# A change to a kernel

A Trainium2 kernel in raw Bass. Each change is traced through the code before it is run; then its result is given, and at the end why.

## The inputs

From the reference program:

~~~python
kernel_name = 'mk_decoder_preln_d1_seqx_r4_e1fce4'
~~~

The reference program's inputs, by name, type and shape:

~~~text
x: float32 [16, 128, 512]
ctx_512: float32 [16, 128, 128]
L0_attn_Wq: float32 [512, 512]
L0_attn_bq: float32 [512]
L0_attn_Wk: float32 [512, 512]
L0_attn_bk: float32 [512]
L0_attn_Wv: float32 [512, 512]
L0_attn_bv: float32 [512]
L0_attn_Wo: float32 [512, 512]
L0_attn_bo: float32 [512]
L0_xattn_Wq: float32 [512, 512]
L0_xattn_Wkv_expand: float32 [1024, 128]
L0_xattn_Wout: float32 [512, 512]
L0_ffn_gate_kernel: float32 [512, 32]
L0_ffn_gate_proj: float32 [32, 512, 192]
L0_ffn_up_proj: float32 [32, 512, 192]
L0_ffn_down_proj: float32 [32, 192, 512]
~~~

## The kernel

This version passes the check below. Parts that the changes do not touch are left out, as marked.

~~~python
from contextlib import ExitStack
import concourse.bass as bass
from concourse import mybir
ALU = mybir.AluOpType
ACT = mybir.ActivationFunctionType
AX_X = mybir.AxisListType.X
F32 = mybir.dt.float32
BF16 = mybir.dt.bfloat16
U32 = mybir.dt.uint32
I32 = mybir.dt.int32
P = 128
SEQS, TOK, D = 16, 128, 512
HEADS, HD = 16, 32
KC = D // P
EXPERTS, TOP_K, MID = 32, 8, 192
TOKENS = SEQS * TOK
TILE = 256
SUBS = TILE // P
LIST_ROWS = EXPERTS * TOKENS + TILE
MOE_TILES = (TOKENS * TOP_K // TILE + EXPERTS - 1 + 1) // 2 * 2
DUMP = TILE
INV_SQRT_HD = float(HD) ** -0.5
EPS = 1e-5
ROUTE_LINKS = 14
def after(eng, sem, count):
    if isinstance(count, int) and count <= 0:
        return
    eng.wait_ge(sem, count)
def apart(eng):
    eng.nop(nofuse=True)
def build(nc, x, ctxT, w_attn, w_kv, w_gate, w_gu, w_dn, biases, ident, identb, rope, causal,
          upper, onesb, iota_e, list_rows0, iota_p, list_fill, out):
    with ExitStack() as ctx:
        def sb(name, shape, dt=F32):
            return ctx.enter_context(nc.sbuf_tensor(name, shape, dt))
        def sem(name):
            return ctx.enter_context(nc.semaphore(name))
        h_dram = nc.dram_tensor("h_rows", (TOKENS + DUMP, D), F32, kind="Internal").ap()
        list_dram = nc.dram_tensor("expert_lists", (LIST_ROWS, 2), U32, kind="Internal").ap()
        tab_dram = nc.dram_tensor("tile_table", (P, 2), I32, kind="Internal").ap()
        S = ctx.enter_context(nc.psum_tensor("scores_ps", [P, 4, 512], F32))
        T = [ctx.enter_context(nc.psum_tensor(f"t{n}_ps", [P, 512], F32)) for n in range(2)]
        A = ctx.enter_context(nc.psum_tensor("a_ps", [P, 512], F32))
        B = ctx.enter_context(nc.psum_tensor("b_ps", [P, 512], F32))
        ident_sb = sb("ident_sb", [P, P])
# ... lines 46 to 84 left out
        top_v = sb("top_v", [P, TOP_K])
# ... lines 86 to 88 left out
        top_r = sb("top_r", [P, 1])
# ... lines 90 to 96 left out
        rec = sb("rec", [P, TOP_K, 2], U32)
        tok_f = sb("tok_f", [P, 1])
        def sems(names):
            return {n: sem(n) for n in names.split()}
        g = sems("consts_in w_self_in w_rest_in zeroed dump_out half_set cum_zero "
# ... lines 102 to 112 left out
        m = sems("cum_mm tab_link tab_out tab_in w0_in w1_in l0_in l1_in g0_in g1_in xT_mm xT_act xT_dve "
                 "gu_mm silu_done inter_done dn_mm y_act y_dve added")
        steps = [
            -1, 0, 1, 2]
        LOOP = (3, SEQS - 1)
        tail = [SEQS - 1, SEQS, SEQS + 1]
        def run_steps(eng, step):
            for i in steps:
                step(i, i >= 0, i >= 1, i >= 2, True)
            with eng.Fori(*LOOP) as i:
                step(i, True, True, True, True)
            for i in tail:
                step(i, i < SEQS, i <= SEQS, True, False)
        with ExitStack() as wctx:
            def wsb(name, shape, dt=F32):
                return wctx.enter_context(nc.sbuf_tensor(name, shape, dt))
# ... lines 129 to 133 left out
            def _(sp):
                for dst, src in ((ident_sb, ident), (identb_sb, identb), (rope_sb, rope), (causal_sb, causal),
                                 (upper_sb, upper), (onesb_sb, onesb), (iota_e_sb, iota_e),
                                 (rows0_sb, list_rows0), (iota_p_sb, iota_p), (bias_sb, biases)):
                    sp.dma_start(dst[:], src).then_inc(g["consts_in"], 16)
                def step(i, own, cross, route, ahead):
                    if ahead:
                        after(sp, xn_done["s"], i + 1)
                        after(sp, g["resid_done"], i + 1)
                        sp.dma_start(x_in[:], x[i + 1] if isinstance(i, int)
                                     else x[bass.ds(i + 1, 1)].rearrange("a t d -> (a t) d")
                                     ).then_inc(g["x_in_s"], 16)
                    if isinstance(i, int) and i == -1:
                        for n in range(3):
                            sp.dma_start(w_sb[:, n], w_attn[:, n]).then_inc(g["w_self_in"], 16)
                        for n in range(3, 6):
                            sp.dma_start(w_sb[:, n], w_attn[:, n]).then_inc(g["w_rest_in"], 16)
                        sp.dma_start(w_kv_sb[:], w_kv).then_inc(g["w_rest_in"], 16)
                        sp.dma_start(w_gate_sb[:], w_gate).then_inc(g["w_rest_in"], 16)
                        sp.dma_start(list_dram.rearrange("(a b) c -> a (b c)", a=P),
                                     list_fill).then_inc(g["dump_out"], 16)
                        sp.wait_ge(g["zeroed"], 1)
                        for t in (h_dram, out):
                            sp.dma_start(t[TOKENS:].rearrange("(p s) d -> p (s d)", p=P),
                                         zeros_sb[:]).then_inc(g["dump_out"], 16)
                    if own:
                        after(sp, g["vx_mm"], i)
                        sp.dma_start(ctx_in[:], ctxT[i] if isinstance(i, int)
                                     else ctxT[bass.ds(i, 1)].rearrange("a t d -> (a t) d")
                                     ).then_inc(g["ctx_in_s"], 16)
                    if cross:
                        rows = slice((i - 1) * P, i * P) if isinstance(i, int) else bass.ds((i - 1) * P, P)
                        sp.wait_ge(g["x2_done"], i)
                        sp.dma_start(out[rows, :], x2[:]).then_inc(g["x2_out"], 16)
                        sp.wait_ge(xn_done["h"], i)
                        sp.dma_start(h_dram[rows, :], xn["h"][:]).then_inc(g["h_out"], 16)
                run_steps(sp, step)
            @block.tensor
            def _(pe):
                def transposes(dst, src, done):
                    for c in range(KC):
                        mm = nc.tensor.transpose(dst[:, c * P:(c + 1) * P], src[:, c * P:(c + 1) * P], ident_sb[:])
                    mm.then_inc(done, 1)
                def project(dst, lhsT, w, done):
                    for c in range(KC):
                        mm = nc.tensor.matmul(dst[:], lhsT[:, c], w[:, c], start=(c == 0), stop=(c == KC - 1))
                    mm.then_inc(done, 1)
# ... lines 181 to 305 left out
            def _(act):
                def exps(c, j):
                    after(act, pT_tr[c], 4 * j)
                    after(act, rinv_done[c], j)
                    act.wait_ge(nmax_done[c], j + 1)
                    for r in range(4):
                        for k in range(KC):
                            n = 4 * r + k
                            nc.scalar.activation(probs[c][:, n], S[:, r, k * TOK:(k + 1) * TOK], ACT.Exp,
                                                 bias=nmax[c][:, n:n + 1],
                                                 accum_out=rsum[c][:, n:n + 1]).then_inc(exp_done[c], 1)
                def pT_half(c, j):
                    after(act, pv_mm[c], j)
                    for r in (0, 2):
                        act.wait_ge(pT_tr[c], 4 * j + r + 1)
                        nc.scalar.copy(pT[c][:, 4 * r:4 * r + 4].rearrange("p h t -> p (h t)"), T[0][:]
                                       ).then_inc(pT_act[c], 1)
                def oT_copy(c, j, src):
                    act.wait_ge(oT_tr[c], j + 1)
                    after(act, wo_mm[c], j)
                    nc.scalar.copy(oT[c][:].rearrange("p k t -> p (k t)"), src[:]).then_inc(oT_done[c], 1)
                def step(i, own, cross, route, ahead):
                    if own:
                        exps("s", i)
                    if route:
                        act.wait_ge(g["lmax_done"], i - 1)
                        after(act, g["route_link"], ROUTE_LINKS * (i - 3) + 2)
                        nc.scalar.activation(gate_e[:], T[1][:, 0:EXPERTS], ACT.Exp, bias=lmax[:]
                                             ).then_inc(g["ex_done"], 1)
                    if own:
                        pT_half("s", i)
                        oT_copy("s", i, B)
                    if cross:
                        exps("x", i - 1)
                        pT_half("x", i - 1)
                    if ahead:
                        act.wait_ge(g["qT_tr"], i + 2)
                        after(act, scores_mm["s"], i + 1)
                        nc.scalar.mul(qT["s"][:].rearrange("p k t -> p (k t)"), A[:], INV_SQRT_HD
                                      ).then_inc(qT_done["s"], 1)
                    if cross:
                        oT_copy("x", i - 1, T[1])
                run_steps(act, step)
            @block.vector
            def _(dve):
                def flat(t):
                    return t[:].rearrange("p k t -> p (k t)")
# ... lines 353 to 366 left out
                def invert_sums(c, j):
                    dve.wait_ge(exp_done[c], HEADS * (j + 1))
                    nc.vector.reciprocal(rinv[c][:], rsum[c][:]).then_inc(rinv_done[c], 1)
# ... lines 370 to 384 left out
                def link(j, n, ins):
                    ins.then_inc(g["route_link"], 1)
                    dve.wait_ge(g["route_link"], ROUTE_LINKS * j + n)
# ... lines 388 to 390 left out
                def step(i, own, cross, route, ahead):
# ... lines 392 to 420 left out
                    if route:
# ... lines 422 to 430 left out
                        link(j, 5, nc.vector.tensor_scalar(rec[:].bitcast(F32)[:, :, 1], top_v[:], top_r[:], None,
                                                           ALU.mult))
# ... lines 433 to 439 left out
                    if own:
                        dve.wait_ge(wo_mm["s"], i + 1)
                        dve.wait_ge(g["resid_done"], i + 1)
                        after(dve, g["held_done"], i)
                        nc.vector.tensor_tensor(x1[:], A[:], resid[:], ALU.add).then_inc(g["x1_done"], 1)
                        dve.wait_ge(g["x1_done"], i + 1)
                        norm_stats("x", i, x1)
# ... lines 447 to 509 left out
            def _(pool):
                nc.gpsimd.memset(half_sb[:], -0.5).then_inc(g["half_set"], 1)
                pool.wait_ge(g["half_set"], 1)
                pool.wait_ge(g["consts_in"], 16 * 10)
                nc.gpsimd.tensor_copy(tok_f[:], iota_p_sb[:]).then_inc(g["tok_adv"], 1)
                pool.wait_ge(g["dump_out"], 16 * 3)
                def inv_std(c, j):
                    pool.wait_ge(mv_done[c], j + 1)
                    apart(pool)
                    nc.gpsimd.tensor_scalar(vare[c][:], mv[c][:, 1:2], EPS, None, ALU.add).then_inc(vare_done[c], 1)
                    pool.wait_ge(vare_done[c], j + 1)
                    nc.gpsimd.tensor_tensor(rstd[c][:], vare[c][:], half_sb[:], ALU.pow).then_inc(rstd_done[c], 1)
                def step(i, own, cross, route, ahead):
                    if own:
                        inv_std("x", i)
                    if ahead:
                        inv_std("s", i + 1)
                        pool.wait_ge(g["x_in_s"], 16 * (i + 2))
                        after(pool, g["x1_done"], i + 1)
                        nc.gpsimd.tensor_tensor(resid[:], x_in[:], bias_sb[:, 3], ALU.add
                                                ).then_inc(g["resid_done"], 1)
                        after(pool, g["rope_done"], i + 1)
                        pool.wait_ge(g["qk_done"], 2 * (i + 2))
                        src = qk[:].rearrange("p a (h s d) -> p (a h) s d", s=2, d=HD // 2)
                        dst = rope_s[:].rearrange("p a (h s d) -> p (a h) s d", s=2, d=HD // 2)
                        sin = rope_sb[:, 1].rearrange("p (s d) -> p s d", s=2)
                        for s in range(2):
                            nc.gpsimd.tensor_tensor(
                                dst[:, :, s], src[:, :, 1 - s],
                                sin[:, s].unsqueeze(1).to_broadcast([P, 2 * HEADS, HD // 2]), ALU.mult
                            ).then_inc(g["rope_s_done"], 1)
                    if route:
                        j = i - 2
                        after(pool, g["list_out"], 16 * TOP_K * (i - 2))
                        pool.wait_ge(g["tok_adv"], i - 1)
                        apart(pool)
                        nc.gpsimd.tensor_copy(rec[:, :, 0], tok_f[:].to_broadcast([P, TOP_K])
                                              ).then_inc(g["rec_tok"], 1)
                        pool.wait_ge(g["rec_tok"], i - 1)
                        apart(pool)
                        nc.gpsimd.tensor_scalar(tok_f[:], tok_f[:], float(TOK), None, ALU.add
                                                ).then_inc(g["tok_adv"], 1)
                        pool.wait_ge(g["route_link"], ROUTE_LINKS * j + 13)
                        apart(pool)
                        for k in range(TOP_K):
                            pool.indirect_dma_start(
                                out=list_dram[:, :], out_offset=bass.IndirectOffsetOnAxis(ap=pos_u[:, k:k + 1], axis=0),
                                in_=rec[:, k, :], in_offset=None).then_inc(g["list_out"], 16)
                    if cross:
                        inv_std("h", i - 1)
                    if own:
                        pool.wait_ge(g["x1_done"], i + 1)
                        after(pool, g["x2_done"], i)
                        apart(pool)
                        nc.gpsimd.tensor_copy(x1_held[:], x1[:]).then_inc(g["held_done"], 1)
                run_steps(pool, step)
        cnt = sb("cnt", [P, EXPERTS])
# ... lines 567 to 577 left out
        tab_row = sb("tab_row", [1, 2 * P], I32)
        gu_sb = sb("gu_sb", [P, 2, KC, 2 * MID])
        dn_a = sb("dn_a", [P, 2, D])
        dn_b = sb("dn_b", [P, 2, D])
        lst = sb("lst", [P, 2, SUBS, 2], U32)
        xg = sb("xg", [P, 2, SUBS, D])
        xgT = sb("xgT", [P, 2, KC, TILE])
        silu_a = sb("silu_a", [P, TILE])
        silu_b = sb("silu_b", [P, TILE])
        int_a = sb("int_a", [P, TILE])
        int_b = sb("int_b", [P, TILE])
        y = sb("y", [P, 2, SUBS, D])
        lst_f = lst[:].bitcast(F32)
        MA = P
        MB = MID - P
        block2 = ctx.enter_context(nc.Block())
        PAIRS = MOE_TILES // 2
        @block2.sync
        def _(sp):
            sp.wait_ge(m["tab_link"], 13)
            sp.dma_start(tab_dram, tab[:]).then_inc(m["tab_out"], 16)
            sp.wait_ge(m["tab_out"], 16)
            sp.dma_start(tab_row[:], tab_dram.rearrange("(o p) c -> o (p c)", o=1)).then_inc(m["tab_in"], 16)
            sp.wait_ge(m["tab_in"], 16)
            sp.wait_ge(g["list_out"], 16 * TOP_K * SEQS)
            def load(t, s, waits):
                e = sp.value_load(tab_row[0:1, bass.ds(2 * t, 1)], min_val=0, max_val=EXPERTS - 1)
                r = sp.value_load(tab_row[0:1, bass.ds(2 * t + 1, 1)], min_val=0, max_val=LIST_ROWS - TILE)
                if waits:
                    sp.wait_ge(m["added"], 16 * SUBS * (t - 1))
                sp.dma_start(lst[:, s], list_dram[bass.ds(r, TILE), :].rearrange("(s p) c -> p s c", s=SUBS)
                             ).then_inc(m[f"l{s}_in"], 16)
                if waits:
                    sp.wait_ge(m["dn_mm"], SUBS * (t - 1))
                sp.dma_start(gu_sb[:, s], w_gu[bass.ds(e, 1)].rearrange("a p k n -> (a p) k n")
                             ).then_inc(m[f"w{s}_in"], 16)
                sp.dma_start(dn_a[:, s], w_dn[bass.ds(e, 1), 0:MA].rearrange("a p n -> (a p) n")
                             ).then_inc(m[f"w{s}_in"], 16)
                sp.dma_start(dn_b[0:MB, s], w_dn[bass.ds(e, 1), MA:MID].rearrange("a p n -> (a p) n")
                             ).then_inc(m[f"w{s}_in"], 16)
            for s in range(2):
                load(s, s, False)
            with sp.Fori(1, PAIRS) as i:
                for s in range(2):
                    load(2 * i + s, s, True)
            sp.wait_ge(m["added"], 16 * SUBS * MOE_TILES)
            sp.wait_ge(g["x2_out"], 16 * SEQS)
            sp.wait_ge(g["h_out"], 16 * SEQS)
        @block2.gpsimd
        def _(pool):
            pool.wait_ge(g["h_out"], 16 * SEQS)
            pool.wait_ge(g["x2_out"], 16 * SEQS)
            def gather(t, s, n, waits):
                if waits:
                    pool.wait_ge(m["xT_mm"], 2 * (t - 1))
                pool.wait_ge(m[f"l{s}_in"], 16 * n)
                apart(pool)
                for q in range(SUBS):
                    pool.indirect_dma_start(
                        out=xg[:, s, q], out_offset=None, in_=h_dram[:, :],
                        in_offset=bass.IndirectOffsetOnAxis(ap=lst[:, s, q, 0:1], axis=0)
                    ).then_inc(m[f"g{s}_in"], 16)
            def add(t, s, last):
                if last:
                    pool.wait_ge(m["added"], 16 * SUBS * t)
                pool.wait_ge(m["y_act"], t + 1)
                pool.wait_ge(m["y_dve"], t + 1)
                apart(pool)
                for q in range(SUBS):
                    pool.indirect_dma_start(
                        out=out[:, :], out_offset=bass.IndirectOffsetOnAxis(ap=lst[:, s, q, 0:1], axis=0),
                        in_=y[:, s, q], in_offset=None, compute_op=ALU.add).then_inc(m["added"], 16)
            gather(0, 0, 1, False)
            gather(1, 1, 1, False)
            add(0, 0, False)
            with pool.Fori(1, PAIRS) as i:
                gather(2 * i, 0, i + 1, True)
                add(2 * i - 1, 1, True)
                gather(2 * i + 1, 1, i + 1, True)
                add(2 * i, 0, True)
            add(MOE_TILES - 1, 1, True)
        @block2.tensor
        def _(pe):
            pe.wait_ge(g["route_link"], ROUTE_LINKS * SEQS)
            nc.tensor.matmul(A[:, 0:EXPERTS], onesb_sb[:], chosen_cum[:], start=True, stop=True
                             ).then_inc(m["cum_mm"], 1)
            def turn(t, s, n, waits):
                pe.wait_ge(m[f"g{s}_in"], 16 * SUBS * n)
                if waits:
                    pe.wait_ge(m["xT_act"], t)
                    pe.wait_ge(m["xT_dve"], t)
                for k in range(KC):
                    for q in range(SUBS):
                        mm = nc.tensor.transpose(S[:, k // 2, (k % 2) * TILE + q * P:(k % 2) * TILE + (q + 1) * P],
                                                 xg[:, s, q, k * P:(k + 1) * P], ident_sb[:])
                    if k % 2:
                        mm.then_inc(m["xT_mm"], 1)
            def gate_up(t, s, n, waits):
                pe.wait_ge(m["xT_act"], t + 1)
                pe.wait_ge(m["xT_dve"], t + 1)
                pe.wait_ge(m[f"w{s}_in"], 48 * n)
                if waits:
                    pe.wait_ge(m["inter_done"], 2 * t)
                for c, dst in ((0, S[:, 2, 0:TILE]), (1, S[:, 2, TILE:2 * TILE]), (2, S[:, 3, 0:TILE])):
                    for k in range(KC):
                        mm = nc.tensor.matmul(dst, gu_sb[:, s, k, c * P:(c + 1) * P], xgT[:, s, k],
                                              start=(k == 0), stop=(k == KC - 1))
                    if c:
                        mm.then_inc(m["gu_mm"], 1)
            def down(t, s, waits):
                pe.wait_ge(m["inter_done"], 2 * (t + 1))
                if waits:
                    pe.wait_ge(m["y_act"], t)
                    pe.wait_ge(m["y_dve"], t)
                for q in range(SUBS):
                    nc.tensor.matmul(T[q][:], int_a[:, q * P:(q + 1) * P], dn_a[:, s], start=True, stop=False)
                    nc.tensor.matmul(T[q][:], int_b[0:MB, q * P:(q + 1) * P], dn_b[0:MB, s],
                                     start=False, stop=True).then_inc(m["dn_mm"], 1)
            turn(0, 0, 1, False)
            gate_up(0, 0, 1, False)
            turn(1, 1, 1, True)
            down(0, 0, False)
            with pe.Fori(1, PAIRS) as i:
                gate_up(2 * i - 1, 1, i, True)
                turn(2 * i, 0, i + 1, True)
                down(2 * i - 1, 1, True)
                gate_up(2 * i, 0, i + 1, True)
                turn(2 * i + 1, 1, i + 1, True)
                down(2 * i, 0, True)
            gate_up(MOE_TILES - 1, 1, PAIRS, True)
            down(MOE_TILES - 1, 1, True)
        @block2.scalar
        def _(act):
            def xT_copy(t, s, waits):
                act.wait_ge(m["xT_mm"], 2 * t + 1)
                if waits:
                    act.wait_ge(m["gu_mm"], 2 * (t - 1))
                nc.scalar.copy(xgT[:, s, 0:2].rearrange("p k t -> p (k t)"), S[:, 0]).then_inc(m["xT_act"], 1)
            def silu(t):
                for c, dst, src in ((1, silu_a[:], S[:, 2, 0:TILE]), (2, silu_b[0:MB], S[0:MB, 3, 0:TILE])):
                    act.wait_ge(m["gu_mm"], 2 * t + c)
                    after(act, m["inter_done"], 2 * (t - 1) + c)
                    nc.scalar.activation(dst, src, ACT.Silu).then_inc(m["silu_done"], 1)
            def weigh(t, s, waits):
                act.wait_ge(m["dn_mm"], 2 * t + 1)
                if waits:
                    act.wait_ge(m["added"], 16 * SUBS * (t - 1))
                nc.scalar.activation(y[:, s, 0], T[0][:], ACT.Copy, scale=lst_f[:, s, 0, 1:2]
                                     ).then_inc(m["y_act"], 1)
            xT_copy(0, 0, False)
            silu(0)
            xT_copy(1, 1, False)
            weigh(0, 0, False)
            silu(1)
            xT_copy(2, 0, True)
            weigh(1, 1, False)
            silu(2)
            xT_copy(3, 1, True)
            weigh(2, 0, True)
            with act.Fori(2, PAIRS) as i:
                silu(2 * i - 1)
                xT_copy(2 * i, 0, True)
                weigh(2 * i - 1, 1, True)
                silu(2 * i)
                xT_copy(2 * i + 1, 1, True)
                weigh(2 * i, 0, True)
            silu(MOE_TILES - 1)
            weigh(MOE_TILES - 1, 1, True)
        @block2.vector
        def _(dve):
            def link(n, ins):
                ins.then_inc(m["tab_link"], 1)
                dve.wait_ge(m["tab_link"], n)
            dve.wait_ge(m["cum_mm"], 1)
            link(1, nc.vector.tensor_scalar(cnt[:], A[:, 0:EXPERTS], float(TILE - 1), None, ALU.add))
            link(2, nc.vector.tensor_copy(cnt_i[:], cnt[:]))
            link(3, nc.vector.tensor_scalar(cnt_s[:], cnt_i[:], TILE.bit_length() - 1, None,
                                            ALU.arith_shift_right))
            link(4, nc.vector.tensor_copy(ntile[:], cnt_s[:]))
            link(5, nc.vector.tensor_tensor_scan(ncum[:], zeros_sb[:, 0:EXPERTS], ntile[:], 0.0, ALU.add, ALU.add))
            link(6, nc.vector.tensor_scalar(passed[:], ncum[:], iota_p_sb[:], None, ALU.is_le))
            link(7, nc.vector.tensor_tensor(passed_n[:], passed[:], ntile[:], ALU.mult))
            link(8, nc.vector.tensor_reduce(tab_e[:], passed[:], AX_X, ALU.add))
            link(9, nc.vector.tensor_reduce(tab_a[:], passed_n[:], AX_X, ALU.add))
            link(10, nc.vector.tensor_scalar(tab_b[:], tab_a[:], iota_p_sb[:], -float(TILE), ALU.subtract, ALU.mult))
            link(11, nc.vector.scalar_tensor_tensor(tab_c[:], tab_e[:], float(TOKENS), tab_b[:], ALU.mult, ALU.add))
            link(12, nc.vector.tensor_scalar(tab[:, 1:2], tab_c[:], float(EXPERTS * TOKENS), None, ALU.min))
            link(13, nc.vector.tensor_scalar(tab[:, 0:1], tab_e[:], float(EXPERTS - 1), None, ALU.min))
            def xT_copy(t, s, waits):
                dve.wait_ge(m["xT_mm"], 2 * t + 2)
                if waits:
                    dve.wait_ge(m["gu_mm"], 2 * (t - 1))
                nc.vector.tensor_copy(xgT[:, s, 2:4].rearrange("p k t -> p (k t)"), S[:, 1]
                                      ).then_inc(m["xT_dve"], 1)
            def inter(t):
                if not (isinstance(t, int) and t == 0):
                    dve.wait_ge(m["dn_mm"], 2 * t)
                dve.wait_ge(m["silu_done"], 2 * t + 1)
                nc.vector.tensor_tensor(int_a[:], S[:, 2, TILE:2 * TILE], silu_a[:], ALU.mult
                                        ).then_inc(m["inter_done"], 1)
                dve.wait_ge(m["silu_done"], 2 * t + 2)
                nc.vector.tensor_tensor(int_b[0:MB], S[MB:2 * MB, 3, 0:TILE], silu_b[0:MB], ALU.mult
                                        ).then_inc(m["inter_done"], 1)
            def weigh(t, s, waits):
                dve.wait_ge(m["dn_mm"], 2 * t + 2)
                if waits:
                    dve.wait_ge(m["added"], 16 * SUBS * (t - 1))
                nc.vector.tensor_scalar(y[:, s, 1], T[1][:], lst_f[:, s, 1, 1:2], None, ALU.mult
                                        ).then_inc(m["y_dve"], 1)
            xT_copy(0, 0, False)
            inter(0)
            xT_copy(1, 1, False)
            weigh(0, 0, False)
            inter(1)
            xT_copy(2, 0, True)
            weigh(1, 1, False)
            inter(2)
            xT_copy(3, 1, True)
            weigh(2, 0, True)
            with dve.Fori(2, PAIRS) as i:
                inter(2 * i - 1)
                xT_copy(2 * i, 0, True)
                weigh(2 * i - 1, 1, True)
                inter(2 * i)
                xT_copy(2 * i + 1, 1, True)
                weigh(2 * i, 0, True)
            inter(MOE_TILES - 1)
            weigh(MOE_TILES - 1, 1, True)
def kernel(**inputs):
# ... lines 807 to 811 left out
    def by_rows(w):
        return w.reshape(w.shape[0] // P, P, w.shape[1]).transpose(1, 0, 2)
    w_attn = np.stack([by_rows(a[n].T) for n in ("L0_attn_Wq", "L0_attn_Wk", "L0_attn_Wv", "L0_attn_Wo",
                                                 "L0_xattn_Wq", "L0_xattn_Wout")], axis=1)
    gate, up = a["L0_ffn_gate_proj"], a["L0_ffn_up_proj"]
    gu = np.concatenate([gate[:, :, :P], up[:, :, :P], gate[:, :, P:], up[:, :, P:]], axis=2)
    gu = gu.reshape(EXPERTS, KC, P, 2 * MID).transpose(0, 2, 1, 3)
    biases = np.broadcast_to(np.stack([a[n] for n in ("L0_attn_bq", "L0_attn_bk", "L0_attn_bv", "L0_attn_bo")]),
                             (P, 4, D))
# ... lines 821 to 824 left out
    rope = np.stack([np.concatenate([cos, cos], 1), np.concatenate([-sin, sin], 1)], axis=1)
    t = np.arange(P)
    causal = np.tile(np.where(t[None, :] > t[:, None], -1e30, 0.0), (1, 4))
    fill = np.zeros((LIST_ROWS, 2), np.uint32)
    fill[:, 0] = TOKENS + np.arange(LIST_ROWS) % DUMP
    arrays = {
        "x": a["x"], "ctxT": a["ctx_512"].transpose(0, 2, 1), "w_attn": w_attn,
        "w_kv": a["L0_xattn_Wkv_expand"].T, "w_gate": by_rows(a["L0_ffn_gate_kernel"]),
        "w_gu": gu, "w_dn": a["L0_ffn_down_proj"], "biases": biases,
# ... lines 834 to 843 left out
    args = [nc.dram_tensor(k, v.shape, mybir.dt.from_np(v.dtype), kind="ExternalInput").ap()
            for k, v in arrays.items()]
    out = nc.dram_tensor("out_rows", (TOKENS + DUMP, D), F32, kind="ExternalOutput").ap()
# ... lines 847 to 850 left out
~~~

## The check

Each version is built for the chip and then run in the instruction-level simulator with its race detector on. The run must end, and the outputs must be finite and agree with the reference within bounds. A version can fail by a data race, a semaphore race, a deadlock, NaN or inf, wrong values, a read of memory that it has not written, or a refusal by the build. The simulator fills memory that was never written with NaN and refuses most reads of bytes that still belong to an earlier tile.

## Change 1, to the kernel above

~~~diff
--- before.py
+++ after.py
@@ -6,6 +6,7 @@
 AX_X = mybir.AxisListType.X
 F32 = mybir.dt.float32
 BF16 = mybir.dt.bfloat16
+F16 = mybir.dt.float16
 U32 = mybir.dt.uint32
 I32 = mybir.dt.int32
 P = 128
@@ -17,7 +18,12 @@
 TILE = 256
 SUBS = TILE // P
 LIST_ROWS = EXPERTS * TOKENS + TILE
-MOE_TILES = (TOKENS * TOP_K // TILE + EXPERTS - 1 + 1) // 2 * 2
+RING = 4
+MOE_TILES = -(-(TOKENS * TOP_K // TILE + EXPERTS - 1) // RING) * RING
+AHEAD = 3
+MB = MID - P
+WA = KC * 2 * MID + D
+W_SCALE = 64.0
 DUMP = TILE
 INV_SQRT_HD = float(HD) ** -0.5
 EPS = 1e-5
@@ -28,7 +34,7 @@
     eng.wait_ge(sem, count)
 def apart(eng):
     eng.nop(nofuse=True)
-def build(nc, x, ctxT, w_attn, w_kv, w_gate, w_gu, w_dn, biases, ident, identb, rope, causal,
+def build(nc, x, ctxT, w_attn, w_kv, w_gate, w_a, w_b, biases, ident, identb, rope, causal,
           upper, onesb, iota_e, list_rows0, iota_p, list_fill, out):
     with ExitStack() as ctx:
         def sb(name, shape, dt=F32):
@@ -110,8 +116,9 @@
                 {c: sem(f"{n}_{c}") for c in "sx"} for n in
                 ("qT_done", "kT_done", "v_done", "scores_mm", "nmax_done", "exp_done", "pT_tr", "pT_act",
                  "pT_dve", "rinv_done", "pv_mm", "o_done", "oT_tr", "oT_done", "wo_mm"))
-        m = sems("cum_mm tab_link tab_out tab_in w0_in w1_in l0_in l1_in g0_in g1_in xT_mm xT_act xT_dve "
-                 "gu_mm silu_done inter_done dn_mm y_act y_dve added")
+        m = sems("cum_mm tab_link tab_out tab_in w0_in w1_in l0_in l1_in l2_in l3_in g0_in g1_in g2_in g3_in "
+                 "wa_hi_done wa_lo_done wb_hi_done wb_lo_done xT_mm xT_hi_done xT_lo_done gu_mm silu_done "
+                 "mid_done mid_hi_done mid_lo_done dn_mm y_act y_dve added")
         steps = [
             -1, 0, 1, 2]
         LOOP = (3, SEQS - 1)
@@ -428,8 +435,8 @@
                         link(j, 2, nc.vector.max_index(top_i[:], top_v[:], gate_e[:]))
                         link(j, 3, nc.vector.tensor_reduce(top_s[:], top_v[:], AX_X, ALU.add))
                         link(j, 4, nc.vector.reciprocal(top_r[:], top_s[:]))
-                        link(j, 5, nc.vector.tensor_scalar(rec[:].bitcast(F32)[:, :, 1], top_v[:], top_r[:], None,
-                                                           ALU.mult))
+                        link(j, 5, nc.vector.tensor_scalar(rec[:].bitcast(F32)[:, :, 1], top_v[:], top_r[:],
+                                                           1.0 / W_SCALE, ALU.mult, ALU.mult))
                         link(j, 6, nc.vector.tensor_copy(top_f[:], top_i[:]))
                         link(j, 7, nc.vector.tensor_tensor(
                             onehot[:], iota_e_sb[:].unsqueeze(1).to_broadcast([P, TOP_K, EXPERTS]),
@@ -576,22 +583,31 @@
         tab_c = sb("tab_c", [P, 1])
         tab = sb("tab", [P, 2], I32)
         tab_row = sb("tab_row", [1, 2 * P], I32)
-        gu_sb = sb("gu_sb", [P, 2, KC, 2 * MID])
-        dn_a = sb("dn_a", [P, 2, D])
-        dn_b = sb("dn_b", [P, 2, D])
-        lst = sb("lst", [P, 2, SUBS, 2], U32)
-        xg = sb("xg", [P, 2, SUBS, D])
-        xgT = sb("xgT", [P, 2, KC, TILE])
+        wa_in = [sb(f"wa_in{s}", [P, WA]) for s in range(2)]
+        wb_in = [sb(f"wb_in{s}", [MB, D]) for s in range(2)]
+        wa = {(n, s): sb(f"wa_{n}{s}", [P, WA], F16) for n in ("hi", "lo") for s in range(2)}
+        wb = {(n, s): sb(f"wb_{n}{s}", [MB, D], F16) for n in ("hi", "lo") for s in range(2)}
+        lst = [sb(f"lst{s}", [P, SUBS, 2], U32) for s in range(RING)]
+        xg = [sb(f"xg{s}", [P, SUBS, D]) for s in range(RING)]
+        xgT = {(n, s): sb(f"xgT_{n}{s}", [P, KC, TILE], F16) for n in ("hi", "lo") for s in range(2)}
         silu_a = sb("silu_a", [P, TILE])
-        silu_b = sb("silu_b", [P, TILE])
-        int_a = sb("int_a", [P, TILE])
-        int_b = sb("int_b", [P, TILE])
-        y = sb("y", [P, 2, SUBS, D])
-        lst_f = lst[:].bitcast(F32)
-        MA = P
-        MB = MID - P
+        silu_b = sb("silu_b", [MB, TILE])
+        mid_a = sb("mid_a", [P, TILE])
+        mid_b = sb("mid_b", [MB, TILE])
+        ma = {n: sb(f"ma_{n}", [P, TILE], F16) for n in ("hi", "lo")}
+        mb = {n: sb(f"mb_{n}", [MB, TILE], F16) for n in ("hi", "lo")}
+        y = [sb(f"y{s}", [P, SUBS, D]) for s in range(2)]
+        PARTS = (("hi", "hi"), ("hi", "lo"), ("lo", "hi"))
         block2 = ctx.enter_context(nc.Block())
-        PAIRS = MOE_TILES // 2
+        GROUPS = MOE_TILES // RING
+        def run_tiles(eng, tile):
+            for u in range(RING):
+                tile(u, u, 0, RING)
+            with eng.Fori(1, GROUPS - 1) as n:
+                for u in range(RING):
+                    tile(n * RING + u, u, n, RING)
+            for u in range(RING):
+                tile((GROUPS - 1) * RING + u, u, GROUPS - 1, RING - 1 - u)
         @block2.sync
         def _(sp):
             sp.wait_ge(m["tab_link"], 13)
@@ -600,26 +616,29 @@
             sp.dma_start(tab_row[:], tab_dram.rearrange("(o p) c -> o (p c)", o=1)).then_inc(m["tab_in"], 16)
             sp.wait_ge(m["tab_in"], 16)
             sp.wait_ge(g["list_out"], 16 * TOP_K * SEQS)
-            def load(t, s, waits):
+            def load_list(t, u):
+                r = sp.value_load(tab_row[0:1, bass.ds(2 * t + 1, 1)], min_val=0, max_val=LIST_ROWS - TILE)
+                after(sp, m["added"], 16 * SUBS * (t - RING + 1))
+                sp.dma_start(lst[u][:], list_dram[bass.ds(r, TILE), :].rearrange("(s p) c -> p s c", s=SUBS)
+                             ).then_inc(m[f"l{u}_in"], 16)
+            def load_weights(t, u):
                 e = sp.value_load(tab_row[0:1, bass.ds(2 * t, 1)], min_val=0, max_val=EXPERTS - 1)
-                r = sp.value_load(tab_row[0:1, bass.ds(2 * t + 1, 1)], min_val=0, max_val=LIST_ROWS - TILE)
-                if waits:
-                    sp.wait_ge(m["added"], 16 * SUBS * (t - 1))
-                sp.dma_start(lst[:, s], list_dram[bass.ds(r, TILE), :].rearrange("(s p) c -> p s c", s=SUBS)
-                             ).then_inc(m[f"l{s}_in"], 16)
-                if waits:
-                    sp.wait_ge(m["dn_mm"], SUBS * (t - 1))
-                sp.dma_start(gu_sb[:, s], w_gu[bass.ds(e, 1)].rearrange("a p k n -> (a p) k n")
-                             ).then_inc(m[f"w{s}_in"], 16)
-                sp.dma_start(dn_a[:, s], w_dn[bass.ds(e, 1), 0:MA].rearrange("a p n -> (a p) n")
-                             ).then_inc(m[f"w{s}_in"], 16)
-                sp.dma_start(dn_b[0:MB, s], w_dn[bass.ds(e, 1), MA:MID].rearrange("a p n -> (a p) n")
-                             ).then_inc(m[f"w{s}_in"], 16)
-            for s in range(2):
-                load(s, s, False)
-            with sp.Fori(1, PAIRS) as i:
-                for s in range(2):
-                    load(2 * i + s, s, True)
+                after(sp, m["wa_lo_done"], t - 1)
+                after(sp, m["wb_lo_done"], t - 1)
+                sp.dma_start(wa_in[u % 2][:], w_a[bass.ds(e, 1)].rearrange("a p n -> (a p) n")
+                             ).then_inc(m[f"w{u % 2}_in"], 16)
+                sp.dma_start(wb_in[u % 2][:], w_b[bass.ds(e, 1)].rearrange("a p n -> (a p) n")
+                             ).then_inc(m[f"w{u % 2}_in"], 16)
+            for u in range(AHEAD):
+                load_list(u, u)
+            load_weights(0, 0)
+            load_weights(1, 1)
+            def tile(t, u, n, left):
+                if left >= AHEAD:
+                    load_list(t + AHEAD, (u + AHEAD) % RING)
+                if left >= 2:
+                    load_weights(t + 2, u + 2)
+            run_tiles(sp, tile)
             sp.wait_ge(m["added"], 16 * SUBS * MOE_TILES)
             sp.wait_ge(g["x2_out"], 16 * SEQS)
             sp.wait_ge(g["h_out"], 16 * SEQS)
@@ -627,122 +646,122 @@
         def _(pool):
             pool.wait_ge(g["h_out"], 16 * SEQS)
             pool.wait_ge(g["x2_out"], 16 * SEQS)
-            def gather(t, s, n, waits):
-                if waits:
-                    pool.wait_ge(m["xT_mm"], 2 * (t - 1))
-                pool.wait_ge(m[f"l{s}_in"], 16 * n)
+            def gather(t, u, n):
+                after(pool, m["xT_mm"], 2 * (t - RING + 1))
+                pool.wait_ge(m[f"l{u}_in"], 16 * (n + 1))
                 apart(pool)
                 for q in range(SUBS):
                     pool.indirect_dma_start(
-                        out=xg[:, s, q], out_offset=None, in_=h_dram[:, :],
-                        in_offset=bass.IndirectOffsetOnAxis(ap=lst[:, s, q, 0:1], axis=0)
-                    ).then_inc(m[f"g{s}_in"], 16)
-            def add(t, s, last):
-                if last:
-                    pool.wait_ge(m["added"], 16 * SUBS * t)
+                        out=xg[u][:, q], out_offset=None, in_=h_dram[:, :],
+                        in_offset=bass.IndirectOffsetOnAxis(ap=lst[u][:, q, 0:1], axis=0)
+                    ).then_inc(m[f"g{u}_in"], 16)
+            for u in range(AHEAD):
+                gather(u, u, 0)
+            def weights_hi(t, u, n):
+                pool.wait_ge(m[f"w{u % 2}_in"], 32 * (2 * n + u // 2 + 1))
+                after(pool, m["dn_mm"], SUBS * (t - 1))
+                apart(pool)
+                nc.gpsimd.tensor_scalar(wb["hi", u % 2][:], wb_in[u % 2][:], W_SCALE, None, ALU.mult
+                                        ).then_inc(m["wb_hi_done"], 1)
+            weights_hi(0, 0, 0)
+            weights_hi(1, 1, 0)
+            def tile(t, u, n, left):
+                if left >= AHEAD:
+                    gather(t + AHEAD, (u + AHEAD) % RING, n + (u + AHEAD) // RING)
+                after(pool, m["added"], 16 * SUBS * t)
                 pool.wait_ge(m["y_act"], t + 1)
                 pool.wait_ge(m["y_dve"], t + 1)
                 apart(pool)
                 for q in range(SUBS):
                     pool.indirect_dma_start(
-                        out=out[:, :], out_offset=bass.IndirectOffsetOnAxis(ap=lst[:, s, q, 0:1], axis=0),
-                        in_=y[:, s, q], in_offset=None, compute_op=ALU.add).then_inc(m["added"], 16)
-            gather(0, 0, 1, False)
-            gather(1, 1, 1, False)
-            add(0, 0, False)
-            with pool.Fori(1, PAIRS) as i:
-                gather(2 * i, 0, i + 1, True)
-                add(2 * i - 1, 1, True)
-                gather(2 * i + 1, 1, i + 1, True)
-                add(2 * i, 0, True)
-            add(MOE_TILES - 1, 1, True)
+                        out=out[:, :], out_offset=bass.IndirectOffsetOnAxis(ap=lst[u][:, q, 0:1], axis=0),
+                        in_=y[u % 2][:, q], in_offset=None, compute_op=ALU.add).then_inc(m["added"], 16)
+                if left >= 2:
+                    weights_hi(t + 2, (u + 2) % RING, n + (u + 2) // RING)
+            run_tiles(pool, tile)
         @block2.tensor
         def _(pe):
             pe.wait_ge(g["route_link"], ROUTE_LINKS * SEQS)
             nc.tensor.matmul(A[:, 0:EXPERTS], onesb_sb[:], chosen_cum[:], start=True, stop=True
                              ).then_inc(m["cum_mm"], 1)
-            def turn(t, s, n, waits):
-                pe.wait_ge(m[f"g{s}_in"], 16 * SUBS * n)
-                if waits:
-                    pe.wait_ge(m["xT_act"], t)
-                    pe.wait_ge(m["xT_dve"], t)
+            def turn(t, u, n):
+                pe.wait_ge(m[f"g{u}_in"], 16 * SUBS * (n + 1))
+                after(pe, m["xT_hi_done"], 2 * t)
+                after(pe, m["xT_lo_done"], 2 * t)
                 for k in range(KC):
                     for q in range(SUBS):
                         mm = nc.tensor.transpose(S[:, k // 2, (k % 2) * TILE + q * P:(k % 2) * TILE + (q + 1) * P],
-                                                 xg[:, s, q, k * P:(k + 1) * P], ident_sb[:])
+                                                 xg[u][:, q, k * P:(k + 1) * P], ident_sb[:])
                     if k % 2:
                         mm.then_inc(m["xT_mm"], 1)
-            def gate_up(t, s, n, waits):
-                pe.wait_ge(m["xT_act"], t + 1)
-                pe.wait_ge(m["xT_dve"], t + 1)
-                pe.wait_ge(m[f"w{s}_in"], 48 * n)
-                if waits:
-                    pe.wait_ge(m["inter_done"], 2 * t)
+            def gate_up(t, s):
+                pe.wait_ge(m["xT_lo_done"], 2 * (t + 1))
+                pe.wait_ge(m["wa_lo_done"], t + 1)
                 for c, dst in ((0, S[:, 2, 0:TILE]), (1, S[:, 2, TILE:2 * TILE]), (2, S[:, 3, 0:TILE])):
+                    if c != 1:
+                        after(pe, m["mid_done"], 2 * t - 1 + c // 2)
                     for k in range(KC):
-                        mm = nc.tensor.matmul(dst, gu_sb[:, s, k, c * P:(c + 1) * P], xgT[:, s, k],
-                                              start=(k == 0), stop=(k == KC - 1))
+                        for i, (wn, xn_) in enumerate(PARTS):
+                            w = wa[wn, s][:, k * 2 * MID + c * P:k * 2 * MID + (c + 1) * P]
+                            mm = nc.tensor.matmul(dst, w, xgT[xn_, s][:, k], start=(k == 0 and i == 0),
+                                                  stop=(k == KC - 1 and i == len(PARTS) - 1))
                     if c:
                         mm.then_inc(m["gu_mm"], 1)
-            def down(t, s, waits):
-                pe.wait_ge(m["inter_done"], 2 * (t + 1))
-                if waits:
-                    pe.wait_ge(m["y_act"], t)
-                    pe.wait_ge(m["y_dve"], t)
+            def down(t, s):
+                pe.wait_ge(m["mid_lo_done"], 2 * (t + 1))
+                pe.wait_ge(m["wb_lo_done"], t + 1)
+                after(pe, m["y_act"], t)
+                after(pe, m["y_dve"], t)
                 for q in range(SUBS):
-                    nc.tensor.matmul(T[q][:], int_a[:, q * P:(q + 1) * P], dn_a[:, s], start=True, stop=False)
-                    nc.tensor.matmul(T[q][:], int_b[0:MB, q * P:(q + 1) * P], dn_b[0:MB, s],
-                                     start=False, stop=True).then_inc(m["dn_mm"], 1)
-            turn(0, 0, 1, False)
-            gate_up(0, 0, 1, False)
-            turn(1, 1, 1, True)
-            down(0, 0, False)
-            with pe.Fori(1, PAIRS) as i:
-                gate_up(2 * i - 1, 1, i, True)
-                turn(2 * i, 0, i + 1, True)
-                down(2 * i - 1, 1, True)
-                gate_up(2 * i, 0, i + 1, True)
-                turn(2 * i + 1, 1, i + 1, True)
-                down(2 * i, 0, True)
-            gate_up(MOE_TILES - 1, 1, PAIRS, True)
-            down(MOE_TILES - 1, 1, True)
+                    cols = slice(q * P, (q + 1) * P)
+                    for i, (mn, wn) in enumerate(PARTS):
+                        nc.tensor.matmul(T[q][:], ma[mn][:, cols], wa[wn, s][:, 2 * MID * KC:], start=(i == 0), stop=False)
+                    for i, (mn, wn) in enumerate(PARTS):
+                        mm = nc.tensor.matmul(T[q][:], mb[mn][:, cols], wb[wn, s][:], start=False,
+                                              stop=(i == len(PARTS) - 1))
+                    mm.then_inc(m["dn_mm"], 1)
+            turn(0, 0, 0)
+            gate_up(0, 0)
+            def tile(t, u, n, left):
+                if left >= 1:
+                    turn(t + 1, (u + 1) % RING, n + (u + 1) // RING)
+                down(t, u % 2)
+                if left >= 1:
+                    gate_up(t + 1, (u + 1) % 2)
+            run_tiles(pe, tile)
         @block2.scalar
         def _(act):
-            def xT_copy(t, s, waits):
-                act.wait_ge(m["xT_mm"], 2 * t + 1)
-                if waits:
-                    act.wait_ge(m["gu_mm"], 2 * (t - 1))
-                nc.scalar.copy(xgT[:, s, 0:2].rearrange("p k t -> p (k t)"), S[:, 0]).then_inc(m["xT_act"], 1)
-            def silu(t):
-                for c, dst, src in ((1, silu_a[:], S[:, 2, 0:TILE]), (2, silu_b[0:MB], S[0:MB, 3, 0:TILE])):
+            def weights_hi(t, u, n):
+                act.wait_ge(m[f"w{u % 2}_in"], 32 * (2 * n + u // 2 + 1))
+                after(act, m["dn_mm"], SUBS * (t - 1))
+                nc.scalar.mul(wa["hi", u % 2][:], wa_in[u % 2][:], W_SCALE).then_inc(m["wa_hi_done"], 1)
+            def xT_hi(t, s):
+                for h in range(2):
+                    act.wait_ge(m["xT_mm"], 2 * t + h + 1)
+                    after(act, m["gu_mm"], 2 * (t - 1))
+                    nc.scalar.copy(xgT["hi", s][:, 2 * h:2 * h + 2].rearrange("p k t -> p (k t)"), S[:, h]
+                                   ).then_inc(m["xT_hi_done"], 1)
+            weights_hi(0, 0, 0)
+            xT_hi(0, 0)
+            weights_hi(1, 1, 0)
+            def tile(t, u, n, left):
+                if left >= 1:
+                    xT_hi(t + 1, (u + 1) % 2)
+                for c, dst, src in ((1, silu_a, S[:, 2, 0:TILE]), (2, silu_b, S[0:MB, 3, 0:TILE])):
                     act.wait_ge(m["gu_mm"], 2 * t + c)
-                    after(act, m["inter_done"], 2 * (t - 1) + c)
-                    nc.scalar.activation(dst, src, ACT.Silu).then_inc(m["silu_done"], 1)
-            def weigh(t, s, waits):
+                    after(act, m["mid_done"], 2 * (t - 1) + c)
+                    nc.scalar.activation(dst[:], src, ACT.Silu, scale=1.0 / W_SCALE).then_inc(m["silu_done"], 1)
+                for c, hi, src in ((1, ma["hi"], mid_a), (2, mb["hi"], mid_b)):
+                    act.wait_ge(m["mid_done"], 2 * t + c)
+                    after(act, m["dn_mm"], SUBS * t)
+                    nc.scalar.copy(hi[:], src[:]).then_inc(m["mid_hi_done"], 1)
                 act.wait_ge(m["dn_mm"], 2 * t + 1)
-                if waits:
-                    act.wait_ge(m["added"], 16 * SUBS * (t - 1))
-                nc.scalar.activation(y[:, s, 0], T[0][:], ACT.Copy, scale=lst_f[:, s, 0, 1:2]
+                after(act, m["added"], 16 * SUBS * (t - 1))
+                nc.scalar.activation(y[u % 2][:, 0], T[0][:], ACT.Copy, scale=lst[u][:].bitcast(F32)[:, 0, 1:2]
                                      ).then_inc(m["y_act"], 1)
-            xT_copy(0, 0, False)
-            silu(0)
-            xT_copy(1, 1, False)
-            weigh(0, 0, False)
-            silu(1)
-            xT_copy(2, 0, True)
-            weigh(1, 1, False)
-            silu(2)
-            xT_copy(3, 1, True)
-            weigh(2, 0, True)
-            with act.Fori(2, PAIRS) as i:
-                silu(2 * i - 1)
-                xT_copy(2 * i, 0, True)
-                weigh(2 * i - 1, 1, True)
-                silu(2 * i)
-                xT_copy(2 * i + 1, 1, True)
-                weigh(2 * i, 0, True)
-            silu(MOE_TILES - 1)
-            weigh(MOE_TILES - 1, 1, True)
+                if left >= 2:
+                    weights_hi(t + 2, (u + 2) % RING, n + (u + 2) // RING)
+            run_tiles(act, tile)
         @block2.vector
         def _(dve):
             def link(n, ins):
@@ -763,46 +782,45 @@
             link(11, nc.vector.scalar_tensor_tensor(tab_c[:], tab_e[:], float(TOKENS), tab_b[:], ALU.mult, ALU.add))
             link(12, nc.vector.tensor_scalar(tab[:, 1:2], tab_c[:], float(EXPERTS * TOKENS), None, ALU.min))
             link(13, nc.vector.tensor_scalar(tab[:, 0:1], tab_e[:], float(EXPERTS - 1), None, ALU.min))
-            def xT_copy(t, s, waits):
-                dve.wait_ge(m["xT_mm"], 2 * t + 2)
-                if waits:
-                    dve.wait_ge(m["gu_mm"], 2 * (t - 1))
-                nc.vector.tensor_copy(xgT[:, s, 2:4].rearrange("p k t -> p (k t)"), S[:, 1]
-                                      ).then_inc(m["xT_dve"], 1)
-            def inter(t):
-                if not (isinstance(t, int) and t == 0):
-                    dve.wait_ge(m["dn_mm"], 2 * t)
-                dve.wait_ge(m["silu_done"], 2 * t + 1)
-                nc.vector.tensor_tensor(int_a[:], S[:, 2, TILE:2 * TILE], silu_a[:], ALU.mult
-                                        ).then_inc(m["inter_done"], 1)
-                dve.wait_ge(m["silu_done"], 2 * t + 2)
-                nc.vector.tensor_tensor(int_b[0:MB], S[MB:2 * MB, 3, 0:TILE], silu_b[0:MB], ALU.mult
-                                        ).then_inc(m["inter_done"], 1)
-            def weigh(t, s, waits):
+            def weights_lo(t, s):
+                dve.wait_ge(m["wa_hi_done"], t + 1)
+                after(dve, m["dn_mm"], SUBS * (t - 1))
+                nc.vector.scalar_tensor_tensor(wa["lo", s][:], wa_in[s][:], W_SCALE, wa["hi", s][:], ALU.mult,
+                                               ALU.subtract).then_inc(m["wa_lo_done"], 1)
+                dve.wait_ge(m["wb_hi_done"], t + 1)
+                nc.vector.scalar_tensor_tensor(wb["lo", s][:], wb_in[s][:], W_SCALE, wb["hi", s][:], ALU.mult,
+                                               ALU.subtract).then_inc(m["wb_lo_done"], 1)
+            def xT_lo(t, s):
+                for h in range(2):
+                    dve.wait_ge(m["xT_hi_done"], 2 * t + h + 1)
+                    after(dve, m["gu_mm"], 2 * (t - 1))
+                    cols = slice(2 * h, 2 * h + 2)
+                    nc.vector.tensor_tensor(xgT["lo", s][:, cols].rearrange("p k t -> p (k t)"), S[:, h],
+                                            xgT["hi", s][:, cols].rearrange("p k t -> p (k t)"), ALU.subtract
+                                            ).then_inc(m["xT_lo_done"], 1)
+            weights_lo(0, 0)
+            xT_lo(0, 0)
+            weights_lo(1, 1)
+            def tile(t, u, n, left):
+                if left >= 1:
+                    xT_lo(t + 1, (u + 1) % 2)
+                for c, dst, src, gate in ((1, mid_a, S[:, 2, TILE:2 * TILE], silu_a),
+                                          (2, mid_b, S[MB:2 * MB, 3, 0:TILE], silu_b)):
+                    dve.wait_ge(m["silu_done"], 2 * t + c)
+                    after(dve, m["mid_hi_done"], 2 * (t - 1) + c)
+                    nc.vector.scalar_tensor_tensor(dst[:], src, 1.0 / W_SCALE, gate[:], ALU.mult, ALU.mult
+                                                   ).then_inc(m["mid_done"], 1)
+                for c, lo, hi, src in ((1, ma["lo"], ma["hi"], mid_a), (2, mb["lo"], mb["hi"], mid_b)):
+                    dve.wait_ge(m["mid_hi_done"], 2 * t + c)
+                    after(dve, m["dn_mm"], SUBS * t)
+                    nc.vector.tensor_tensor(lo[:], src[:], hi[:], ALU.subtract).then_inc(m["mid_lo_done"], 1)
                 dve.wait_ge(m["dn_mm"], 2 * t + 2)
-                if waits:
-                    dve.wait_ge(m["added"], 16 * SUBS * (t - 1))
-                nc.vector.tensor_scalar(y[:, s, 1], T[1][:], lst_f[:, s, 1, 1:2], None, ALU.mult
+                after(dve, m["added"], 16 * SUBS * (t - 1))
+                nc.vector.tensor_scalar(y[u % 2][:, 1], T[1][:], lst[u][:].bitcast(F32)[:, 1, 1:2], None, ALU.mult
                                         ).then_inc(m["y_dve"], 1)
-            xT_copy(0, 0, False)
-            inter(0)
-            xT_copy(1, 1, False)
-            weigh(0, 0, False)
-            inter(1)
-            xT_copy(2, 0, True)
-            weigh(1, 1, False)
-            inter(2)
-            xT_copy(3, 1, True)
-            weigh(2, 0, True)
-            with dve.Fori(2, PAIRS) as i:
-                inter(2 * i - 1)
-                xT_copy(2 * i, 0, True)
-                weigh(2 * i - 1, 1, True)
-                inter(2 * i)
-                xT_copy(2 * i + 1, 1, True)
-                weigh(2 * i, 0, True)
-            inter(MOE_TILES - 1)
-            weigh(MOE_TILES - 1, 1, True)
+                if left >= 2:
+                    weights_lo(t + 2, u % 2)
+            run_tiles(dve, tile)
 def kernel(**inputs):
     import ml_dtypes
     import numpy as np
@@ -815,7 +833,9 @@
                                                  "L0_xattn_Wq", "L0_xattn_Wout")], axis=1)
     gate, up = a["L0_ffn_gate_proj"], a["L0_ffn_up_proj"]
     gu = np.concatenate([gate[:, :, :P], up[:, :, :P], gate[:, :, P:], up[:, :, P:]], axis=2)
-    gu = gu.reshape(EXPERTS, KC, P, 2 * MID).transpose(0, 2, 1, 3)
+    gu = gu.reshape(EXPERTS, KC, P, 2 * MID).transpose(0, 2, 1, 3).reshape(EXPERTS, P, -1)
+    down = a["L0_ffn_down_proj"]
+    w_a = np.concatenate([gu, down[:, :P]], axis=2)
     biases = np.broadcast_to(np.stack([a[n] for n in ("L0_attn_bq", "L0_attn_bk", "L0_attn_bv", "L0_attn_bo")]),
                              (P, 4, D))
     half = HD // 2
@@ -830,7 +850,7 @@
     arrays = {
         "x": a["x"], "ctxT": a["ctx_512"].transpose(0, 2, 1), "w_attn": w_attn,
         "w_kv": a["L0_xattn_Wkv_expand"].T, "w_gate": by_rows(a["L0_ffn_gate_kernel"]),
-        "w_gu": gu, "w_dn": a["L0_ffn_down_proj"], "biases": biases,
+        "w_a": w_a, "w_b": down[:, P:], "biases": biases,
         "ident": np.eye(P, dtype=np.float32), "identb": np.eye(P).astype(ml_dtypes.bfloat16),
         "rope": rope.astype(np.float32), "causal": causal.astype(ml_dtypes.bfloat16),
         "upper": (t[:, None] < t[None, :]).astype(ml_dtypes.bfloat16),
~~~

### Trace

1. The diff, in order.
 - Adds `F16`, `RING = 4`, a new `MOE_TILES`, `AHEAD = 3`, `WA`, `W_SCALE`.
 - `w_gu`/`w_dn` become `w_a`/`w_b`; the semaphores in `m` are renamed and extended.
 - Link 5 scales `rec` by `1.0 / W_SCALE`.
 - New buffers: `wa_in`, `wb_in`, fp16 `wa`, `wb`, `xgT`, `ma`, `mb`; fp32 `mid_a`, `mid_b`; four-slot `lst` and `xg`; two-slot `y`.
 - `run_tiles` drives all engines: sync loads lists and weights; gpsimd gathers, scales `wb` and adds; PE runs three products per k; ACT makes hi parts; DVE makes lo parts.
 - Host packs `w_a` and `w_b`.

2. Constants. 2048·8/256 + 31 = 95, rounded up to 96, the old count too ((64+32)//2·2 = 96). `GROUPS` = 24. `run_tiles` covers tiles 0-3, `Fori(1, 23)` tiles 4-91, then 92-95 with `left` 3, 2, 1, 0. `WA` = 4·384+512 = 2048, matching the host concatenation of 1536 and 512 columns.

3. List slots. Can `lst` be overwritten while in use? `load_list(t)` waits `added >= 32*(t - 3)`, which is every add up to tile t-4, the slot's previous owner. At t=4 that is 32, issued in trip t=1; in the last group only u=0 loads, tile 95. ACT and DVE read that slot before `y_act`/`y_dve`, which the add waits for. Closed.

4. `added` as a counter. The Trainium skill's DMA page warns that two DMAs in flight on one semaphore can meet a threshold early. Pool waits `added >= 32*t` before issuing tile t's pair, so only one pair is in flight, and every waiter asks for a full multiple of 32. `l{u}_in` is reloaded only after the previous list's adds, hence after its gather wait. `g{u}_in` gains 32 per tile, and the next gather waits `xT_mm >= 2*(t-3)`, after PE consumed the old count. Closed.

5. Weight landing buffers. `load_weights(t)` waits `wa_lo_done` and `wb_lo_done` at t-1, meaning tile t-2's lo parts are made. The lo instructions wait for hi, so ACT's and Pool's reads of `wa_in`/`wb_in` are finished, and both `w_in` waiters have passed. Count for tile t is t//2+1 pairs: `32*(2*n + u//2 + 1)` gives 32, 32, 64, 64 for tiles 0-3, then 96 for tile 4 through `(u+2)//RING`. The call with u+2 of 4 or 5 indexes only `u % 2`. Closed.

6. Converted weights. `wa hi`, `wa lo` and `wb hi` wait `dn_mm >= 2*(t-1)`, so `down(t-2)` is complete, and `gate_up(t-2)` precedes it in PE order (PE matmuls complete in order, per the Trainium skill's TensorE page). `wb lo` follows the same DVE wait. Could ACT overwrite `wa hi` while DVE reads it for t-2? `gate_up(t-2)` waited `wa_lo_done`; likewise `down` waited `wb_lo_done`. Closed.

7. Transposes. Banks S0 and S1 are rewritten by `turn(t)` after `xT_hi_done` and `xT_lo_done` reach 2t. ACT h=1 reads bank 1 while DVE h=0 reads bank 0, and DVE h waits `xT_hi_done >= 2*t+h+1`. Same-bank reads are therefore separated, as the PSUM page's collision warning demands. `xgT` slots wait `gu_mm >= 2*(t-1)`, the end of `gate_up(t-2)`, which itself waited for that tile's lo reads.

8. Gate and up. For t=1, c=0 waits `mid_done >= 1`, so tile 0's bank 2 is read; c=2 waits 2, so bank 3 is read. ACT reads bank 2 after `gu_mm` 2t+1, when c=0 and c=1 are finished; DVE waits `silu_done`. Does c=1's start flag damage c=0? It clears bits, not data, and c=0's group is finished. `silu_a`/`silu_b` are rewritten after `mid_done` 2(t-1)+c.

9. `mid` buffers. DVE rewrites `mid_a` for t after `mid_hi_done` 2(t-1)+c, covering ACT. DVE's own lo read of t-1 completed: DVE waited `dn_mm >= 2t`, and `down(t-1)` waited `mid_lo_done >= 2t`. The same-engine read of `mid_a` by the lo subtraction passes through ACT's wait on `mid_done`. `ma`/`mb` wait `dn_mm >= 2*t`. T banks wait `y_act`, `y_dve` at t; ACT reads T[0] at 2t+1 and DVE T[1] at 2t+2. `y` waits `added` 32(t-1), the slot's previous tile.

10. Does a cycle exist? Start: SP loads lists 0-2 and weights 0-1; Pool gathers 0-2, then makes `wb hi` 0 and 1; ACT makes weights 0, xT 0, weights 1; DVE follows; PE does `turn(0)`, `gate_up(0)`. Trip t: `turn(t+1)` needs splits of t, done a trip earlier; ACT and DVE split t+1; silu needs `gate_up(t)`, which PE issued before `down(t)`; `down` needs mid lo; y, then add, then `weights_hi(t+2)`. SP's `load_list(t+3)` needs adds through t-1; its `load_weights(t+2)` needs lo weights of t, made in trip t-2. `gate_up(t+1)` needs weights from trip t-1. Pool's `gather(t+3)` needs that list and `turn(t-1)`. All point backward; tail guards match across engines. No cycle.

11. Values. Gate and up are 64 times too large; Silu's scale and the `mid` factor divide once each. Down rows come through both `wa` and `wb`, scaled by 64, undone by `rec`; hidden uses of link 5 are not seen. Only lo·lo is dropped, about 2^-22 relative. The fp16 range would need inputs above 65504, or weights above about 1000, which normalised rows and ordinary weights do not suggest.

12. Legality. Matmul operands are both fp16 with fp32 PSUM; transposes stay fp32. `mid_b` has one PSUM input (partitions 64-127) and one SBUF tensor, so no second PSUM or mismatched SBUF pair. The two-SBUF STT ops start at partition 0. Pool touches only SBUF. K=64 operands `mb` and `wb` both have 64 rows. `rec` mixes a pointer and an immediate, as link 10 does.

13. Space and registers. New tiles take 79936 bytes per partition against 49184, after `wctx` closed; `w_sb` appears to have been freed. The total needs left-out declarations and cannot be formed. SP's `value_load` calls grow from 8 to 24 in program text; the Trainium skill does not say how many registers are held, so no fault follows.

14. Forecast: no ordering gap or count error was found. The riskiest new access is ACT's overwrite of `wa["hi", s]` for t+2 beside PE and DVE readers, closed by `after(act, m["dn_mm"], SUBS * (t - 1))` with `down`'s waits. A pass is expected, with residual doubt over unseen space and registers.

Verdict before the run: it passes the check (chance of passing: 83 in 100).

### Result

The version passed the check.

## Why change 1 passed

A near version was refused by the build:

~~~text
ValueError: I-3201: Engine Pool is invalid for TensorScalarPtr instruction. Must be DVE. A scalar_tensor_tensor runs only on the Vector engine (DVE), and the compiler refuses the program. Use nc.vector.scalar_tensor_tensor
  line 645, in build: @block2.gpsimd
  line 680, in _: run_tiles(pool, tile, AHEAD)
  line 605, in run_tiles: tile(u, u, 0, True)
  line 668, in tile: nc.gpsimd.scalar_tensor_tensor(wb["lo", u % 2][:], wb_in[u % 2][:], W_SCALE, wb["hi", u % 2][:],
~~~

From that version to this one (the hunks that bear on the fault; 9 others are left out):

~~~diff
--- before.py
+++ after.py
@@ -664,9 +664,8 @@
                 nc.gpsimd.tensor_scalar(wb["hi", u % 2][:], wb_in[u % 2][:], W_SCALE, None, ALU.mult
                                         ).then_inc(m["wb_hi_done"], 1)
-                pool.wait_ge(m["wb_hi_done"], t + 1)
-                apart(pool)
-                nc.gpsimd.scalar_tensor_tensor(wb["lo", u % 2][:], wb_in[u % 2][:], W_SCALE, wb["hi", u % 2][:],
-                                               ALU.mult, ALU.subtract).then_inc(m["wb_lo_done"], 1)
-                if more:
+            weights_hi(0, 0, 0)
+            weights_hi(1, 1, 0)
+            def tile(t, u, n, left):
+                if left >= AHEAD:
                     gather(t + AHEAD, (u + AHEAD) % RING, n + (u + AHEAD) // RING)
                 after(pool, m["added"], 16 * SUBS * t)
@@ -787,4 +788,7 @@
                 nc.vector.scalar_tensor_tensor(wa["lo", s][:], wa_in[s][:], W_SCALE, wa["hi", s][:], ALU.mult,
                                                ALU.subtract).then_inc(m["wa_lo_done"], 1)
+                dve.wait_ge(m["wb_hi_done"], t + 1)
+                nc.vector.scalar_tensor_tensor(wb["lo", s][:], wb_in[s][:], W_SCALE, wb["hi", s][:], ALU.mult,
+                                               ALU.subtract).then_inc(m["wb_lo_done"], 1)
             def xT_lo(t, s):
                 for h in range(2):
~~~

The easiest place to break was making the low part of `wb`, an instruction whose engine matters before any semaphore does. In this version it is `nc.vector.scalar_tensor_tensor(wb["lo", s][:], wb_in[s][:], W_SCALE, wb["hi", s][:], ALU.mult, ALU.subtract)`.

In the near version it stood on the Pool queue as `nc.gpsimd.scalar_tensor_tensor(wb["lo", u % 2][:], ...)`. The build refused that with I-3201, "Must be DVE". The rule comes from the message.

Pool keeps `nc.gpsimd.tensor_scalar(wb["hi", u % 2][:], ...)`, which the build accepts.

Moving the subtraction split the pair over two engines. `dve.wait_ge(m["wb_hi_done"], t + 1)` now orders DVE behind Pool. `wb_lo_done` gates `down` through `t + 1` and the next load through `t - 1`. DVE has already waited `dn_mm >= SUBS * (t - 1)` for the `wa` low part, so the old `wb["lo", s]` has been consumed.

The near run shows only the refusal; the rest of that version was not run.

On a chip. No chip run of this version is shown, and a pass in the simulator leaves that open.

The trace in hindsight. The forecast was right. The recounts agree: 96 tiles, 24 groups, 2048 columns, 79936 against 49184 bytes, and 24 `value_load` calls against 8.

Steps 5, 6 and 10 decide it for ordering. Step 12 covers legality, but tested memories, dtypes and partitions; it did not test which engine may run `scalar_tensor_tensor`, the point on which the near version failed.

Step 13 left the space total open, since declarations are left out, and the registers, since no count of held registers is given; the accepted build settles both. Its remark that `w_sb` appears to have been freed cannot be checked, because the lines that use `wsb` are left out. Step 11 left hidden uses of link 5 and the fp16 range open; the passing check settles both for these inputs.

To carry over. When a change splits values into high and low parts across engines, check that each engine may run the exact instruction, `scalar_tensor_tensor` on DVE only, and that the low part waits on the other engine's high part.
